# Placement of the PE warm-keeping filler matmuls in the recurrent chunk loop of an RNN plus mixture-of-experts kernel

A Trainium2 kernel in raw Bass, reviewed for correctness before it was run.

## The reference

~~~python
import numpy as np
import jax
import jax.numpy as jnp
def _softmax(x, axis=-1):
    return jax.nn.softmax(x, axis=axis)
def _gelu(x):
    return jax.nn.gelu(x, approximate=True)
def _silu(x):
    return jax.nn.silu(x)
def _sigmoid(x):
    return jax.nn.sigmoid(x)
def _layernorm(x, axis=-1, eps=1e-05):
    m = jnp.mean(x, axis=axis, keepdims=True)
    v = jnp.var(x, axis=axis, keepdims=True)
    return (x - m) / jnp.sqrt(v + eps)
def _scatter_add(tgt, idx, src, axis=0):
    return tgt.at[idx].add(src)
def _segment_sum(src, seg, n):
    return jax.ops.segment_sum(src, seg, n)
kernel_name = 'mk_adaln_ffn_d1_seqx_r8_8eb6b4'
def setup_inputs(seed: int=0):
    np.random.seed(seed)
    _w = jnp.asarray
    def _rec_inputs():
        import jax
        import jax.numpy as jnp
        _rk = jax.random.key(seed)
        x = -0.0003929 + 0.9999 * jax.random.normal(jax.random.fold_in(_rk, 1), (2, 512, 128), jnp.float32)
        _lenS = 512 - jax.random.randint(jax.random.fold_in(_rk, 7), (2,), 0, max(1, 512 // 4) + 1, jnp.int32)
        _lenS2 = 512 - jax.random.randint(jax.random.fold_in(_rk, 8), (2,), 0, max(1, 512 // 4) + 1, jnp.int32)
        cond_1024 = 0.00513981 + 1.0024 * jax.random.normal(jax.random.fold_in(_rk, 11), (2, 128), jnp.float32)
        return (x, cond_1024)
    x, cond_1024 = _rec_inputs()
    def _L0_cond_setup():
        import jax, jax.numpy as jnp
        import numpy as np
        key = jax.random.key(seed)
        k1, k2, k3, k4 = jax.random.split(key, 4)
        B, L, D = (32, 64, 128)
        scale = 1.0 / np.sqrt(D)
        return {'x': jax.random.normal(k1, (B, L, D), dtype=jnp.float32), 'h0': jax.random.normal(k2, (B, D), dtype=jnp.float32), 'Wx': jax.random.normal(k3, (D, D), dtype=jnp.float32) * scale, 'Wh': jax.random.normal(k4, (D, D), dtype=jnp.float32) * scale}
    _L0_cond_all = _L0_cond_setup()
    _L0_cond_in = {k: v for k, v in _L0_cond_all.items() if k in ('Wx', 'Wh')}
    del _L0_cond_all
    def _L0_ffn_setup():
        import jax, jax.numpy as jnp
        import numpy as np
        DIM = 128
        NUM_EXPERTS = 8
        EXPERT_DIM = 384
        B, S = (1, 256)
        key = jax.random.key(seed)
        ks = jax.random.split(key, 7)
        sd = 0.02
        x = jax.random.normal(ks[0], (B, S, DIM), dtype=jnp.float32)
        Wr = jax.random.normal(ks[1], (DIM, NUM_EXPERTS), dtype=jnp.float32) * sd
        br = jnp.zeros((NUM_EXPERTS,), dtype=jnp.float32)
        W1 = jax.random.normal(ks[2], (NUM_EXPERTS, DIM, EXPERT_DIM), dtype=jnp.float32) * sd
        b1 = jnp.zeros((NUM_EXPERTS, EXPERT_DIM), dtype=jnp.float32)
        W2 = jax.random.normal(ks[3], (NUM_EXPERTS, EXPERT_DIM, DIM), dtype=jnp.float32) * sd
        b2 = jnp.zeros((NUM_EXPERTS, DIM), dtype=jnp.float32)
        return {'x': x, 'Wr': Wr, 'br': br, 'W1': W1, 'b1': b1, 'W2': W2, 'b2': b2}
    _L0_ffn_all = _L0_ffn_setup()
    _L0_ffn_in = {k: v for k, v in _L0_ffn_all.items() if k in ('Wr', 'br', 'W1', 'b1', 'W2', 'b2')}
    del _L0_ffn_all
    return {'x': x, 'cond_1024': cond_1024, 'L0_cond_Wx': _L0_cond_in['Wx'], 'L0_cond_Wh': _L0_cond_in['Wh'], 'L0_ffn_Wr': _L0_ffn_in['Wr'], 'L0_ffn_br': _L0_ffn_in['br'], 'L0_ffn_W1': _L0_ffn_in['W1'], 'L0_ffn_b1': _L0_ffn_in['b1'], 'L0_ffn_W2': _L0_ffn_in['W2'], 'L0_ffn_b2': _L0_ffn_in['b2']}
def reference(x, cond_1024, L0_cond_Wx, L0_cond_Wh, L0_ffn_Wr, L0_ffn_br, L0_ffn_W1, L0_ffn_b1, L0_ffn_W2, L0_ffn_b2):
    import jax
    import jax.numpy as jnp
    def _L0_cond_ref(x, h0, Wx, Wh):
        import jax, jax.numpy as jnp
        import numpy as np
        xp = jnp.einsum('bld,de->ble', x, Wx)
        def step(h, xt):
            h_new = jnp.tanh(xt + h @ Wh)
            return (h_new, h_new)
        _, hs = jax.lax.scan(step, h0, jnp.swapaxes(xp, 0, 1))
        return jnp.swapaxes(hs, 0, 1)
    def _L0_ffn_ref(x, Wr, br, W1, b1, W2, b2):
        import jax, jax.numpy as jnp
        import numpy as np
        DIM = 128
        NUM_EXPERTS = 8
        EXPERT_DIM = 384
        B, S = (1, 256)
        router_logits = x @ Wr + br
        expert_idx = jnp.argmax(router_logits, axis=-1)
        onehot = jax.nn.one_hot(expert_idx, NUM_EXPERTS, dtype=x.dtype)
        h = jax.nn.gelu(jnp.einsum('bsd,edh->bseh', x, W1) + b1, approximate=False)
        y = jnp.einsum('bseh,ehd->bsed', h, W2) + b2
        out = jnp.einsum('bsed,bse->bsd', y, onehot)
        return out
    x = x + _L0_ffn_ref(_L0_cond_ref(x, cond_1024, L0_cond_Wx, L0_cond_Wh), L0_ffn_Wr, L0_ffn_br, L0_ffn_W1, L0_ffn_b1, L0_ffn_W2, L0_ffn_b2)
    return x
_drawn_inputs = setup_inputs
def setup_inputs(seed=0):
    import zlib
    import numpy as np
    out = dict(_drawn_inputs(seed))
    spreads = {'L0_ffn_br': (0.0, 0.1), 'L0_ffn_b1': (0.0, 0.399), 'L0_ffn_b2': (0.0, 0.1)}
    factors = {'cond_1024': 8.0}
    for name, (base, spread) in spreads.items():
        noise = np.random.default_rng([zlib.crc32(name.encode()), seed]).standard_normal(out[name].shape)
        drawn = base * np.exp(spread * noise) if base else spread * noise
        out[name] = jnp.asarray(drawn.astype(out[name].dtype))
    for name, factor in factors.items():
        out[name] = (out[name] * factor).astype(out[name].dtype)
    return out
~~~

## The kernel before

This version passed the check below.

~~~python
import concourse.bass as bass
from concourse import mybir
from concourse.alu_op_type import AluOpType as ALU
from contextlib import ExitStack
F32 = mybir.dt.float32
BF16 = mybir.dt.bfloat16
F16 = mybir.dt.float16
ACT = mybir.ActivationFunctionType
B, T, D = 2, 512, 128
E, H = 8, 384
KB = H // 128
C = 32
N = B * C
NCH = T // C
UP = 2.0 ** 10
S_MASK = 2
S_HM = S_MASK + 2
S_MM = S_HM + 3
ROOM = 8
MM1 = KB * E + KB
MM2 = KB * E + 1
def passes_before(n):
    return 4 * n - 3 * min(n // (E + 1), KB)
def slot_of(n):
    return S_MM + passes_before(n) // ROOM
S_GELU = [slot_of((k + 1) * (E + 1) - 1) + 1 for k in range(KB)]
S_TURN, S_STORE = 1, 2
S_XT, S_XP = 3, (4, 5)
S_XT0, S_XP0 = C - 6, (C - 4, C - 3)
S_W1 = 6
B_STEPS = [S_W1 + 5 + 3 * i for i in range(6)]
assert S_W1 + 3 * E < C
assert slot_of(MM1 + MM2 - 1) < C
assert S_GELU[KB - 1] + 2 < slot_of(MM1 + (KB - 1) * E)
def build(nc, x, cond, Wx, Wh, Wr, br, W1, b1, W2, b2, out):
    ctx = ExitStack()
    with ctx:
        def sb(name, shape, dt=F32):
            return ctx.enter_context(nc.sbuf_tensor(name, shape, dt))
        def ps(name, shape, dt=F32):
            return ctx.enter_context(nc.psum_tensor(name, shape, dt))
        def sem(name):
            return ctx.enter_context(nc.semaphore(name))
        x_sb = sb("x_sb", [N, NCH, D])
        cond_sb = sb("cond_sb", [B, D])
        Wx_sb = sb("Wx_sb", [D, D])
        Wh_sb = sb("Wh_sb", [D, D])
        Wr_sb = sb("Wr_sb", [D, E])
        br_sb = sb("br_sb", [N, E])
        W1_sb = sb("W1_sb", [D, E, H])
        W2_sb = sb("W2_sb", [128, E, KB, D])
        b_sb = sb("b_sb", [128, H + D])
        Wh_up = sb("Wh_up", [D, D])
        Wh_rest = sb("Wh_rest", [D, D])
        Wh_part = sb("Wh_part", [D, 3, D], BF16)
        Wh_16 = sb("Wh_16", [D, D], F16)
        Wr_up = sb("Wr_up", [D, E])
        Wr_rest = sb("Wr_rest", [D, E])
        Wr_part = sb("Wr_part", [D, 3, E], BF16)
        Wr_16 = sb("Wr_16", [D, E], F16)
        br_up = sb("br_up", [N, E])
        W1_rest = sb("W1_rest", [D, E, H])
        W1_part = sb("W1_part", [D, 3, E, H], BF16)
        W1_16 = sb("W1_16", [D, E, H], F16)
        W2_rest = sb("W2_rest", [128, E, KB, D])
        W2_part = sb("W2_part", [128, 3, E, KB, D], BF16)
        W2_16 = sb("W2_16", [128, E, KB, D], F16)
        b_rest = sb("b_rest", [128, H + D])
        b_part = sb("b_part", [128, H + D], BF16)
        ident = sb("ident", [128, 128])
        ident16 = sb("ident16", [128, 128], BF16)
        desc = sb("desc", [N, E])
        x_stage = sb("x_stage", [N, 2, D])
        xT = sb("xT", [D, 2, N])
        h0_up = sb("h0_up", [D, B])
        hi = sb("hi", [D, 2, B, C], F16)
        lo = sb("lo", [D, 2, B, C], F16)
        extreme = sb("extreme", [128, 1 + KB])
        logit = sb("logit", [N, E])
        top = sb("top", [N, 1])
        cand = sb("cand", [N, E])
        first = sb("first", [N, 1])
        onehot = sb("onehot", [128, 4, 32], BF16)
        onehotT = sb("onehotT", [128, N], BF16)
        mask_up = sb("mask_up", [128, E, N], F16)
        mask_one = sb("mask_one", [128, E, N], F16)
        hm_hi = sb("hm_hi", [D, E, N], F16)
        hm_lo = sb("hm_lo", [D, E, N], F16)
        g = sb("g", [128, KB, N])
        g_hi = sb("g_hi", [128, KB, N], F16)
        g_lo = sb("g_lo", [128, KB, N], F16)
        gm_hi = sb("gm_hi", [128, KB, E, N], F16)
        gm_lo = sb("gm_lo", [128, KB, E, N], F16)
        yT = sb("yT", [D, N])
        y_sb = sb("y_sb", [N, 2, D])
        pre = ps("pre", [128, 2, 512])
        state = ps("state", [128, 256, B])
        mask = ps("mask", [128, E, N])
        z = ps("z", [128, 2, 512])
        y = ps("y", [128, 4, 128])
        small = ps("small", [128, 4, 128])
        x0_loaded = sem("x0_loaded")
        x_loaded = sem("x_loaded")
        cond_loaded = sem("cond_loaded")
        wx_loaded = sem("wx_loaded")
        wh_loaded = sem("wh_loaded")
        wr_loaded = sem("wr_loaded")
        w1_loaded = sem("w1_loaded")
        w2_loaded = sem("w2_loaded")
        w2_first_loaded = sem("w2_first_loaded")
        b_loaded = sem("b_loaded")
        ident_zeroed = sem("ident_zeroed")
        ident_ready = sem("ident_ready")
        ident16_ready = sem("ident16_ready")
        desc_ready = sem("desc_ready")
        pads_zeroed = sem("pads_zeroed")
        x_staged = sem("x_staged")
        xT_made = sem("xT_made")
        xT_ready = sem("xT_ready")
        projected = sem("projected")
        h0_made = sem("h0_made")
        h0_ready = sem("h0_ready")
        wh_up_ready = sem("wh_up_ready")
        wh_split = sem("wh_split")
        wh_16_ready = sem("wh_16_ready")
        wr_split = sem("wr_split")
        b_split = sem("b_split")
        w1_cast = sem("w1_cast")
        w1_rest = sem("w1_rest")
        w2_cast = sem("w2_cast")
        w2_split = sem("w2_split")
        summed = sem("summed")
        h_ready = sem("h_ready")
        lo_ready = sem("lo_ready")
        logits_made = sem("logits_made")
        route_step = sem("route_step")
        onehot_ready = sem("onehot_ready")
        onehotT_made = sem("onehotT_made")
        onehotT_ready = sem("onehotT_ready")
        mask_made = sem("mask_made")
        mask_up_ready = sem("mask_up_ready")
        mask_one_ready = sem("mask_one_ready")
        hm_ready = sem("hm_ready")
        z_made = sem("z_made")
        g_ready = sem("g_ready")
        g_lo_ready = sem("g_lo_ready")
        gm_ready = sem("gm_ready")
        y_made = sem("y_made")
        yT_ready = sem("yT_ready")
        y_turned = sem("y_turned")
        y_ready = sem("y_ready")
        stored = [sem(f"stored_{q}") for q in range(2)]
        block = ctx.enter_context(nc.Block())
        def columns(buf, q, s):
            if buf is pre:
                return pre[:, q, s:s + C + 1:C]
            return buf[:, q, :, s]
        def before(q, s):
            return (q, s - 1) if s else (1 - q, C - 1)
        @block.sync
        def _(sp):
            sp.dma_start(x_sb[0:C, 0, :], x[0, 0:C, :]).then_inc(x0_loaded, 16)
            sp.dma_start(Wx_sb[:, :], Wx).then_inc(wx_loaded, 16)
            sp.wait_ge(pads_zeroed, 2)
            sp.dma_start(W1_sb[:, :, :], W1.rearrange("e d h -> d e h")).then_inc(w1_loaded, 16)
            for i in range(3):
                sp.dma_start(b_sb[32 * i:32 * i + E, 0:H], b1).then_inc(b_loaded, 16)
                sp.dma_start(b_sb[32 * i:32 * i + E, H:H + D], b2).then_inc(b_loaded, 16)
            for b in range(B):
                sp.dma_start(x_sb[b * C:(b + 1) * C, 1:NCH, :],
                             x[b, C:T, :].rearrange("(c s) d -> s c d", s=C)).then_inc(x_loaded, 16)
            sp.dma_start(W2_sb[:, :, :, :].rearrange("p e k d -> p (e k) d"),
                         W2.rearrange("e (k p) d -> p (e k) d", p=128)).then_inc(w2_loaded, 16)
            def store(c, q):
                sp.wait_ge(y_ready, c + 1)
                for b in range(B):
                    sp.dma_start(out[b, bass.ds(c * C, C), :],
                                 y_sb[b * C:(b + 1) * C, q, :]).then_inc(stored[q], 16)
            with sp.Fori(0, NCH // 2) as pair:
                for q in range(2):
                    store(2 * pair + q, q)
            for q in range(2):
                sp.wait_ge(stored[q], 16 * B * (NCH // 2))
        @block.gpsimd
        def _(pool):
            def stage_x(c, q):
                pool.wait_ge(xT_made, c - 1)
                nc.gpsimd.tensor_copy(x_stage[:, q, :], x_sb[:, c, :]).then_inc(x_staged, 1)
            def split_w2(k):
                w, rest = W2_sb[:, :, k, :], W2_rest[:, :, k, :]
                nc.gpsimd.tensor_tensor(rest, w, W2_part[:, 0, :, k, :], ALU.subtract).then_inc(w2_split, 1)
                pool.wait_ge(w2_split, 3 * k + 1)
                nc.gpsimd.tensor_copy(W2_part[:, 1, :, k, :], rest).then_inc(w2_split, 1)
                pool.wait_ge(w2_split, 3 * k + 2)
                nc.gpsimd.tensor_tensor(W2_part[:, 2, :, k, :], rest, W2_part[:, 1, :, k, :], ALU.subtract)\
                  .then_inc(w2_split, 1)
            pool.dma_start(cond_sb[:, :], cond).then_inc(cond_loaded, 16)
            nc.gpsimd.memset(ident[:, :], 0.0).then_inc(ident_zeroed, 1)
            nc.gpsimd.memset(b_sb[:, :], 0.0).then_inc(pads_zeroed, 1)
            nc.gpsimd.memset(onehot[:, :, :], 0.0).then_inc(pads_zeroed, 1)
            pool.wait_ge(ident_zeroed, 1)
            nc.gpsimd.affine_select(out=ident[:, :], in_=ident[:, :], compare_op=ALU.not_equal, fill=1.0,
                                    base=0, pattern=[[-1, 128]], channel_multiplier=1).then_inc(ident_ready, 1)
            for e in range(E):
                last = nc.gpsimd.memset(desc[:, e:e + 1], float(E - e))
            last.then_inc(desc_ready, 1)
            pool.dma_start(Wr_sb[:, :], Wr).then_inc(wr_loaded, 16)
            pool.dma_start(br_sb[:, :], br.rearrange("(o e) -> o e", o=1).to_broadcast([N, E])).then_inc(wr_loaded, 16)
            pool.dma_start(W2_part[:, 0, :, :, :].rearrange("p e k d -> p (e k) d"),
                           W2.rearrange("e (k p) d -> p (e k) d", p=128)).then_inc(w2_first_loaded, 16)
            pool.wait_ge(wr_loaded, 32)
            nc.gpsimd.tensor_scalar(Wr_up[:, :], Wr_sb[:, :], UP, None, ALU.mult).then_inc(wr_split, 1)
            nc.gpsimd.tensor_scalar(br_up[:, :], br_sb[:, :], UP, None, ALU.mult).then_inc(wr_split, 1)
            nc.gpsimd.tensor_copy(Wr_16[:, :], Wr_sb[:, :]).then_inc(wr_split, 1)
            pool.wait_ge(wr_split, 3)
            nc.gpsimd.tensor_copy(Wr_part[:, 0, :], Wr_up[:, :]).then_inc(wr_split, 1)
            pool.wait_ge(wr_split, 4)
            nc.gpsimd.tensor_tensor(Wr_rest[:, :], Wr_up[:, :], Wr_part[:, 0, :], ALU.subtract).then_inc(wr_split, 1)
            pool.wait_ge(wr_split, 5)
            nc.gpsimd.tensor_copy(Wr_part[:, 1, :], Wr_rest[:, :]).then_inc(wr_split, 1)
            pool.wait_ge(wr_split, 6)
            nc.gpsimd.tensor_tensor(Wr_part[:, 2, :], Wr_rest[:, :], Wr_part[:, 1, :], ALU.subtract)\
              .then_inc(wr_split, 1)
            pool.wait_ge(x_loaded, 16 * B)
            nc.gpsimd.tensor_copy(x_stage[:, 1, :], x_sb[:, 1, :]).then_inc(x_staged, 1)
            pool.wait_ge(w2_loaded, 16)
            pool.wait_ge(w2_first_loaded, 16)
            split_w2(0)
            stage_x(2, 0)
            split_w2(1)
            stage_x(3, 1)
            split_w2(2)
            with pool.Fori(2, NCH // 2) as pair:
                for q in range(2):
                    stage_x(2 * pair + q, q)
        @block.scalar
        def _(act):
            def step(t, q, s):
                act.wait_ge(summed, t + 1)
                nc.scalar.activation(columns(hi, q, s), columns(pre, q, s), ACT.Tanh, scale=1 / UP)
                nc.scalar.activation(state[:, 0, :], columns(pre, q, s), ACT.Tanh, scale=1 / UP).then_inc(h_ready, 1)
            def ffn_slot(c, s):
                if s == S_MASK + 1:
                    act.wait_ge(mask_made, c + 1)
                    nc.scalar.mul(mask_up[:, :, :], mask[:, :, :], UP).then_inc(mask_up_ready, 1)
                for k in range(KB):
                    if s == S_GELU[k]:
                        act.wait_ge(z_made, KB * c + k + 1)
                        nc.scalar.activation(g_hi[:, k, :], z[:, k % 2, 0:N], ACT.Gelu, scale=1 / UP)
                        nc.scalar.activation(g[:, k, :], z[:, k % 2, 0:N], ACT.Gelu, scale=1 / UP)\
                          .then_inc(g_ready, 1)
            def take_y(c):
                act.wait_ge(y_made, c + 1)
                nc.scalar.mul(yT[:, :], y[:, 0, 0:N], 1 / UP).then_inc(yT_ready, 1)
            def cast_w1(e, i):
                if i == 0:
                    nc.scalar.copy(W1_part[:, 0, e, :], W1_sb[:, e, :]).then_inc(w1_cast, 1)
                elif i == 1:
                    nc.scalar.copy(W1_16[:, e, :], W1_sb[:, e, :]).then_inc(w1_cast, 1)
                else:
                    act.wait_ge(w1_rest, 2 * e + 1)
                    nc.scalar.copy(W1_part[:, 1, e, :], W1_rest[:, e, :]).then_inc(w1_cast, 1)
            def cast_w2(k, experts):
                nc.scalar.copy(W2_16[:, experts, k, :], W2_sb[:, experts, k, :]).then_inc(w2_cast, 1)
            act.dma_start(x_sb[C:2 * C, 0, :], x[1, 0:C, :]).then_inc(x0_loaded, 16)
            act.dma_start(Wh_sb[:, :], Wh).then_inc(wh_loaded, 16)
            act.wait_ge(ident_ready, 1)
            nc.scalar.activation(yT[:, 0:1], ident[:, 0:1], ACT.Gelu)
            act.wait_ge(wh_loaded, 16)
            nc.scalar.copy(Wh_16[:, :], Wh_sb[:, :]).then_inc(wh_16_ready, 1)
            def chunk(c, q, residual=True):
                for s in range(C):
                    step(c * C + s, q, s)
                    if s == 0 and residual:
                        take_y(c - 2)
                    ffn_slot(c - 1, s)
            for s in range(C):
                step(s, 0, s)
                e, i = divmod(s - S_W1, 3)
                if 0 <= e < E:
                    if e == 0 and i == 0:
                        act.wait_ge(w1_loaded, 16)
                    cast_w1(e, i)
            for s in range(C):
                step(C + s, 1, s)
                ffn_slot(0, s)
                k, half = divmod(s - S_HM, 2)
                if 0 <= k < KB:
                    if k == 0 and half == 0:
                        act.wait_ge(w2_loaded, 16)
                    cast_w2(k, slice(half * E // 2, (half + 1) * E // 2))
            with act.Fori(1, NCH // 2) as pair:
                for q in range(2):
                    chunk(2 * pair + q, q)
            for s in range(C):
                if s == 0:
                    take_y(NCH - 2)
                ffn_slot(NCH - 1, s)
            take_y(NCH - 1)
        @block.vector
        def _(dve):
            def low_part(out, v, v_hi, by_product):
                return nc.vector.tensor_tensor_reduce(out=out, in0=v, in1=v_hi, scale=UP, scalar=0.0,
                                                      op0=ALU.subtract, op1=ALU.max, accum_out=extreme[:, by_product:by_product + 1])
            def split_state(t, q, s):
                dve.wait_ge(h_ready, t + 1)
                low_part(columns(lo, q, s), state[:, 0, :], columns(hi, q, s), 0).then_inc(lo_ready, 1)
            def ffn_slot(c, q, s):
                chunk_hi = hi[:, q:q + 1, :, :].rearrange("p o b s -> p o (b s)").to_broadcast([D, E, N])
                chunk_lo = lo[:, q:q + 1, :, :].rearrange("p o b s -> p o (b s)").to_broadcast([D, E, N])
                if s == 0:
                    dve.wait_ge(logits_made, c + 1)
                    nc.vector.tensor_tensor_reduce(out=logit[:, :], in0=small[0:N, 0, 0:E], in1=br_up[:, :],
                                                   scale=1.0, scalar=-3.0e38, op0=ALU.add, op1=ALU.max,
                                                   accum_out=top[:, :]).then_inc(route_step, 1)
                    dve.wait_ge(route_step, 3 * c + 1)
                    nc.vector.scalar_tensor_tensor(cand[:, :], logit[:, :], top[:, 0:1], desc[:, :],
                                                   ALU.is_equal, ALU.mult).then_inc(route_step, 1)
                    dve.wait_ge(route_step, 3 * c + 2)
                    nc.vector.tensor_reduce(first[:, :], cand[:, :], mybir.AxisListType.X, ALU.max)\
                      .then_inc(route_step, 1)
                elif s == 1:
                    dve.wait_ge(route_step, 3 * c + 3)
                    nc.vector.tensor_scalar(onehot[0:N, 0:3, 0:E],
                                            cand[:, :].rearrange("p (o e) -> p o e", o=1).to_broadcast([N, 3, E]),
                                            first[:, 0:1], None, ALU.is_equal).then_inc(onehot_ready, 1)
                if s == S_HM:
                    dve.wait_ge(mask_up_ready, c + 1)
                    nc.vector.tensor_tensor(hm_hi[:, :, :], mask_up[:, :, :], chunk_hi, ALU.mult).then_inc(hm_ready, 1)
                    nc.vector.tensor_scalar(mask_one[:, :, :], mask_up[:, :, :], 1 / UP, None, ALU.mult)\
                      .then_inc(mask_one_ready, 1)
                elif s == S_HM + 1:
                    dve.wait_ge(mask_one_ready, c + 1)
                    nc.vector.tensor_tensor(hm_lo[:, :, :], mask_one[:, :, :], chunk_lo, ALU.mult).then_inc(hm_ready, 1)
                elif s == S_HM + 2:
                    dve.wait_ge(onehotT_made, c + 1)
                    nc.vector.tensor_scalar(onehotT[:, :], small[:, 1, 0:N], UP, None, ALU.mult)\
                      .then_inc(onehotT_ready, 1)
                for k in range(KB):
                    if s == S_GELU[k]:
                        dve.wait_ge(g_ready, KB * c + k + 1)
                        low_part(g_lo[:, k, :], g[:, k, :], g_hi[:, k, :], 1 + k).then_inc(g_lo_ready, 1)
                    elif s == S_GELU[k] + 1:
                        nc.vector.tensor_tensor(gm_hi[:, k, :, :], mask_up[:, :, :],
                                                g_hi[:, k:k + 1, :].to_broadcast([128, E, N]), ALU.mult)\
                          .then_inc(gm_ready, 1)
                    elif s == S_GELU[k] + 2:
                        dve.wait_ge(g_lo_ready, KB * c + k + 1)
                        nc.vector.tensor_tensor(gm_lo[:, k, :, :], mask_one[:, :, :],
                                                g_lo[:, k:k + 1, :].to_broadcast([128, E, N]), ALU.mult)\
                          .then_inc(gm_ready, 1)
            def add_residual(c, q):
                dve.wait_ge(y_turned, c + 1)
                dve.wait_ge(stored[q], (c - q) * (16 * B // 2))
                nc.vector.tensor_tensor(y_sb[:, q, :], y[0:N, 1, :], x_sb[:, c, :], ALU.add).then_inc(y_ready, 1)
            def take_xT(c, q):
                dve.wait_ge(xT_made, c + 1)
                nc.vector.tensor_scalar(xT[:, q, :], y[:, 2, 0:N], UP, None, ALU.mult).then_inc(xT_ready, 1)
            def split_w1(e, i):
                if i == 1:
                    dve.wait_ge(w1_cast, 3 * e + 1)
                    nc.vector.tensor_tensor(W1_rest[:, e, :], W1_sb[:, e, :], W1_part[:, 0, e, :], ALU.subtract)\
                      .then_inc(w1_rest, 1)
                elif i == 3:
                    dve.wait_ge(w1_cast, 3 * e + 3)
                    nc.vector.tensor_tensor(W1_part[:, 2, e, :], W1_rest[:, e, :], W1_part[:, 1, e, :], ALU.subtract)\
                      .then_inc(w1_rest, 1)
            dve.wait_ge(ident_ready, 1)
            nc.vector.tensor_copy(ident16[:, :], ident[:, :]).then_inc(ident16_ready, 1)
            take_xT(0, 0)
            dve.wait_ge(h0_made, 1)
            nc.vector.tensor_scalar(h0_up[:, :], y[:, 3, 0:B], UP, None, ALU.mult).then_inc(h0_ready, 1)
            def split(w, rest, part, done, count):
                nc.vector.tensor_scalar(part[0], w, UP, None, ALU.mult).then_inc(done, 1)
                dve.wait_ge(done, count + 1)
                nc.vector.scalar_tensor_tensor(rest, w, UP, part[0], ALU.mult, ALU.subtract).then_inc(done, 1)
                dve.wait_ge(done, count + 2)
                nc.vector.tensor_copy(part[1], rest).then_inc(done, 1)
                dve.wait_ge(done, count + 3)
                nc.vector.tensor_tensor(part[2], rest, part[1], ALU.subtract).then_inc(done, 1)
            dve.wait_ge(pads_zeroed, 2)
            dve.wait_ge(desc_ready, 1)
            dve.wait_ge(wh_loaded, 16)
            split(Wh_sb[:, :], Wh_rest[:, :], [Wh_part[:, i, :] for i in range(3)], wh_split, 0)
            def first_chunk_slot(s):
                if s == B_STEPS[0]:
                    dve.wait_ge(b_loaded, 16 * 6)
                    nc.vector.tensor_copy(b_part[:, :], b_sb[:, :]).then_inc(b_split, 1)
                elif s == B_STEPS[1]:
                    dve.wait_ge(b_split, 1)
                    nc.vector.tensor_tensor(b_rest[:, 0:H], b_sb[:, 0:H], b_part[:, 0:H], ALU.subtract)\
                      .then_inc(b_split, 1)
                elif s == B_STEPS[2]:
                    nc.vector.tensor_tensor(b_rest[:, H:H + D], b_sb[:, H:H + D], b_part[:, H:H + D],
                                            ALU.subtract).then_inc(b_split, 1)
                elif s in B_STEPS[3:5]:
                    i = B_STEPS.index(s) - 2
                    dve.wait_ge(b_split, 3)
                    nc.vector.tensor_copy(b_part[32 * i:32 * i + 32, :], b_rest[32 * i:32 * i + 32, :])\
                      .then_inc(b_split, 1)
                elif s == B_STEPS[5]:
                    dve.wait_ge(b_split, 5)
                    nc.vector.tensor_tensor(b_part[64:96, :], b_rest[64:96, :], b_part[64:96, :], ALU.subtract)\
                      .then_inc(b_split, 1)
            def chunk(c, q, residual=True, ahead=True):
                for s in range(C):
                    split_state(c * C + s, q, s)
                    ffn_slot(c - 1, 1 - q, s)
                    if s == S_STORE and residual:
                        add_residual(c - 2, q)
                    if s == S_XT and ahead:
                        take_xT(c + 1, 1 - q)
            for s in range(C):
                split_state(s, 0, s)
                for e in range(E):
                    split_w1(e, s - S_W1 - 3 * e)
                first_chunk_slot(s)
                if s == S_XT0:
                    take_xT(1, 1)
            dve.wait_ge(wr_split, 7)
            chunk(1, 1, residual=False)
            for c in range(2, NCH - 2):
                chunk(c, c % 2)
            chunk(NCH - 2, 0)
            chunk(NCH - 1, 1, ahead=False)
            for s in range(C):
                ffn_slot(NCH - 1, 1, s)
                if s == S_STORE:
                    add_residual(NCH - 2, 0)
            add_residual(NCH - 1, 1)
        @block.tensor
        def _(pe):
            def transpose_x(c, q):
                pe.wait_ge(x_staged, c)
                nc.tensor.transpose(y[:, 2, 0:N], x_stage[:, q, :], ident[0:N, 0:N]).then_inc(xT_made, 1)
            def project_x(c, q, half):
                if half == 0:
                    pe.wait_ge(xT_ready, c + 1)
                own = slice(half * D // 2, (half + 1) * D // 2)
                nc.tensor.matmul(pre[own, q, 0:N], Wx_sb[:, own], xT[:, q, :], start=True, stop=True)
            def add(out, parts, v_hi, w_16, v_lo, start, stop):
                for i in (0, 1, 2):
                    nc.tensor.matmul(out, parts[i], v_hi, start=start and i == 0, stop=False)
                return nc.tensor.matmul(out, w_16, v_lo, start=False, stop=stop)
            def step(t, q, s):
                def add_state(part, state_part):
                    return nc.tensor.matmul(columns(pre, q, s), part, state_part, start=False, stop=True,
                                            skip_group_check=True)
                pe.wait_ge(h_ready, t)
                for i in (2, 1, 0):
                    add_state(Wh_part[:, i, :], columns(hi, *before(q, s)))
                for f in range(2):
                    nc.tensor.matmul(pre[:, q, 256:320], Wh_16[:, :], Wh_16[:, 0:64], start=False, stop=True, skip_group_check=True)
                pe.wait_ge(lo_ready, t)
                add_state(Wh_16[:, :], columns(lo, *before(q, s))).then_inc(summed, 1)
            def product(c, n):
                if n < MM1:
                    k, e = divmod(n, E + 1)
                    if e == 0 and k == 0:
                        pe.wait_ge(hm_ready, 2 * (c + 1))
                    elif e == 0 and k >= 2:
                        pe.wait_ge(g_ready, KB * c + k - 1)
                    if e < E:
                        cols = slice(k * 128, (k + 1) * 128)
                        add(z[:, k % 2, 0:N], [W1_part[:, i, e, cols] for i in range(3)], hm_hi[:, e, :],
                            W1_16[:, e, cols], hm_lo[:, e, :], start=(e == 0), stop=False)
                    else:
                        if k == 0:
                            pe.wait_ge(onehotT_ready, c + 1)
                        nc.tensor.matmul(z[:, k % 2, 0:N], b_part[:, k * 128:(k + 1) * 128], onehotT[:, :],
                                         start=False, stop=True).then_inc(z_made, 1)
                else:
                    k, e = divmod(n - MM1, E)
                    if k < KB:
                        if e == 0:
                            pe.wait_ge(gm_ready, 2 * (KB * c + k + 1))
                        add(y[:, 0, 0:N], [W2_part[:, i, e, k, :] for i in range(3)], gm_hi[:, k, e, :],
                            W2_16[:, e, k, :], gm_lo[:, k, e, :], start=(k == 0 and e == 0), stop=False)
                    else:
                        nc.tensor.matmul(y[:, 0, 0:N], b_part[:, H:H + D], onehotT[:, :], start=False, stop=True)\
                          .then_inc(y_made, 1)
            def turn_y(c):
                pe.wait_ge(yT_ready, c + 1)
                nc.tensor.transpose(y[0:N, 1, :], yT[:, :], ident[:, :]).then_inc(y_turned, 1)
            def ffn_slot(c, q, s, first=False):
                if s == 0:
                    chunk_hi = hi[:, q, :, :].rearrange("p b s -> p (b s)")
                    chunk_lo = lo[:, q, :, :].rearrange("p b s -> p (b s)")
                    for i in range(3):
                        nc.tensor.matmul(small[0:N, 0, 0:E], chunk_hi, Wr_part[:, i, :], start=(i == 0), stop=False)
                    nc.tensor.matmul(small[0:N, 0, 0:E], chunk_lo, Wr_16[:, :], start=False, stop=True)\
                      .then_inc(logits_made, 1)
                if s == S_MASK:
                    pe.wait_ge(onehot_ready, c + 1)
                    for e in range(E):
                        last = nc.tensor.matmul(mask[:, e, :], onehot[:, 0, e:e + 1].to_broadcast([128, 128]),
                                                ident16[:, 0:N], start=True, stop=True)
                    last.then_inc(mask_made, 1)
                elif s == S_MASK + 1:
                    nc.tensor.matmul(small[:, 1, 0:N], onehot[:, :, :].rearrange("p i e -> p (i e)"),
                                     ident16[:, 0:N], start=True, stop=True).then_inc(onehotT_made, 1)
                elif s >= S_MM:
                    for n in range(MM1 + MM2):
                        if slot_of(n) != s:
                            continue
                        if first and n == 0:
                            pe.wait_ge(w1_cast, 3 * E)
                            pe.wait_ge(w1_rest, 2 * E)
                            pe.wait_ge(b_split, 6)
                        if first and n >= MM1 and (n - MM1) % E == 0 and (n - MM1) // E < KB:
                            pe.wait_ge(w2_cast, 2 * ((n - MM1) // E + 1))
                            pe.wait_ge(w2_split, 3 * ((n - MM1) // E + 1))
                        product(c, n)
            pe.wait_ge(ident_ready, 1)
            pe.wait_ge(x0_loaded, 16 * B)
            nc.tensor.transpose(y[:, 2, 0:N], x_sb[:, 0, :], ident[0:N, 0:N]).then_inc(xT_made, 1)
            pe.wait_ge(cond_loaded, 16)
            pe.wait_ge(xT_ready, 1)
            nc.tensor.transpose(y[:, 3, 0:B], cond_sb[:, :], ident[0:B, 0:B]).then_inc(h0_made, 1)
            pe.wait_ge(wx_loaded, 16)
            project_x(0, 0, 0)
            project_x(0, 0, 1)
            pe.wait_ge(wh_loaded, 16)
            pe.wait_ge(h0_ready, 1)
            nc.tensor.matmul(columns(pre, 0, 0), Wh_sb[:, :], h0_up[:, :], start=False, stop=True,
                             skip_group_check=True).then_inc(summed, 1)
            pe.wait_ge(wh_split, 4)
            pe.wait_ge(wh_16_ready, 1)
            def chunk(c, q, first=False, residual=True, ahead=True):
                for s in range(C):
                    step(c * C + s, q, s)
                    for f in range(0):
                        nc.tensor.matmul(pre[:, 1-q, 256:320], Wh_16[:, :], Wh_16[:, 0:64], start=False, stop=True, skip_group_check=True)
                    if s == 0 and first:
                        pe.wait_ge(wr_split, 7)
                    ffn_slot(c - 1, 1 - q, s, first)
                    if s == S_TURN and residual:
                        turn_y(c - 2)
                    if ahead:
                        if s == S_XT:
                            if residual:
                                pe.wait_ge(y_ready, c - 1)
                            transpose_x(c + 1, 1 - q)
                        elif s in S_XP:
                            project_x(c + 1, 1 - q, S_XP.index(s))
            for s in range(C):
                if s:
                    step(s, 0, s)
                if s == S_XT0:
                    transpose_x(1, 1)
                elif s in S_XP0:
                    project_x(1, 1, S_XP0.index(s))
            chunk(1, 1, first=True, residual=False)
            for c in range(2, NCH - 2):
                chunk(c, c % 2)
            chunk(NCH - 2, 0)
            chunk(NCH - 1, 1, ahead=False)
            pe.wait_ge(lo_ready, T)
            for s in range(C):
                ffn_slot(NCH - 1, 1, s)
                if s == S_TURN:
                    turn_y(NCH - 2)
            turn_y(NCH - 1)
_INS = ["x", "cond_1024", "L0_cond_Wx", "L0_cond_Wh", "L0_ffn_Wr", "L0_ffn_br", "L0_ffn_W1", "L0_ffn_b1",
        "L0_ffn_W2", "L0_ffn_b2"]
_OUTS = [((B, T, D), "float32")]
def kernel(**inputs):
    import numpy as _np
    import concourse.bacc as _bacc
    from concourse import mybir as _mybir
    from concourse.bass_utils import run_bass_kernel_spmd as _run
    nc = _bacc.Bacc("TRN2", target_bir_lowering=False, num_devices=1)
    arrays, args = {}, []
    for name in _INS:
        a = _np.ascontiguousarray(inputs[name])
        arrays[f"in_{name}_dram"] = a
        args.append(nc.dram_tensor(f"in_{name}_dram", a.shape, _mybir.dt.from_np(a.dtype), kind="ExternalInput").ap())
    for i, (shape, dtype) in enumerate(_OUTS):
        dt = _mybir.dt.from_np(_np.dtype(dtype))
        args.append(nc.dram_tensor(f"out_{i}_dram", shape, dt, kind="ExternalOutput").ap())
    build(nc, *args)
    r = _run(nc, [arrays], core_ids=[0])
    got = tuple(r.results[0][f"out_{i}_dram"] for i in range(len(_OUTS)))
    return got[0]
~~~

## The change

The recurrence leaves TensorE idle while ScalarE and VectorE finish each state, most of all in the steps of a chunk that carry few feed-forward products. The change issues two 64-column filler matmuls after the feed-forward work of each such step, so that the array stays busy and its clock stays up. They write columns 256:320 of the current chunk's `pre` bank, which hold no result. An unused zero-trip loop is removed and another is left in the first chunk as a tuning point.

~~~diff
--- before.py
+++ after.py
@@ -528,13 +528,13 @@
             pe.wait_ge(wh_16_ready, 1)
             def chunk(c, q, first=False, residual=True, ahead=True):
                 for s in range(C):
                     step(c * C + s, q, s)
-                    for f in range(0):
-                        nc.tensor.matmul(pre[:, 1-q, 256:320], Wh_16[:, :], Wh_16[:, 0:64], start=False, stop=True, skip_group_check=True)
                     if s == 0 and first:
                         pe.wait_ge(wr_split, 7)
                     ffn_slot(c - 1, 1 - q, s, first)
+                    for f in range(2 if s < S_MM or s>slot_of(MM1+MM2-1) else 0):
+                        nc.tensor.matmul(pre[:, q, 256:320], Wh_16[:, :], Wh_16[:, 0:64], start=False, stop=True, skip_group_check=True)
                     if s == S_TURN and residual:
                         turn_y(c - 2)
                     if ahead:
                         if s == S_XT:
@@ -545,8 +545,10 @@
                             project_x(c + 1, 1 - q, S_XP.index(s))
             for s in range(C):
                 if s:
                     step(s, 0, s)
+                    for f in range(0):
+                        nc.tensor.matmul(pre[:, 1, 256:320], Wh_16[:, :], Wh_16[:, 0:64], start=False, stop=True, skip_group_check=True)
                 if s == S_XT0:
                     transpose_x(1, 1)
                 elif s in S_XP0:
                     project_x(1, 1, S_XP0.index(s))
~~~

## The check

The check is the build for the chip, then a run in the instruction-level simulator with its race detector on. The run must end, and the outputs must be finite and agree with the reference within bounds. The ways it can end:

A. it passes
B. a data race: two accesses to the same memory (SBUF, PSUM or DRAM) that nothing orders, a PSUM bank conflict among them
C. a semaphore race: a wait that different increments can meet, or an increment or clear that is not ordered with a wait and can change what the wait sees
D. deadlock or hang: instructions wait on each other for ever, whether the build finds the cycle, the simulator stops, or the run times out
E. NaN or inf turns up in an output or on the way
F. wrong values: finite, but they differ from the reference by more than the check allows
G. a read of memory that was never written or still holds another tile's data, or an access out of bounds
H. the build refuses the kernel: no space, an operand or instruction that the hardware rules do not allow, or a check of the builder such as low-precision accumulation
I. the chip stops the program with an error

## The review, before the run

**What changes at run time.** The removed loop was `range(0)`, and so is the one added to the first chunk, so neither emits anything. The live change is the pair of matmuls into `pre[:, q, 256:320]` after `ffn_slot`, under `s < S_MM or s>slot_of(MM1+MM2-1)`. `S_MM` is 7. For n = 51, `passes_before` is 204 − 9 = 195, so the last slot is 7 + 24 = 31 and the second condition never holds. The fillers therefore run at s = 0..6 in chunks 1..15, which is 7 × 15 × 2 = 210 matmuls.

**Least trusted place: bank `pre[:, q]`.** `pre` is `[128, 2, 512]` fp32, so each q is exactly one 2 KiB bank. A filler has M = 128 and touches all four quadrants of it.
- The other party is ScalarE. After `act.wait_ge(summed, t + 1)` it runs two Tanh activations that read `columns(pre, q, s)`, in the same bank and on all partitions.
- PE raises `summed` on the last matmul of `step`, so ScalarE's reads start just as PE moves on to `ffn_slot` and the fillers. PE next waits for those reads at `pe.wait_ge(h_ready, t)` of the following step, after the fillers.

**Could something inside `ffn_slot` order them?**
- s = 0: four logit matmuls and no wait, apart from `wr_split` in the first chunk, which says nothing about ScalarE's step.
- s = 1: nothing at all, so the fillers follow `summed` directly.
- s = 2: `onehot_ready`. VectorE raises it in slot 1 after `split_state` of step 1, so it proves the step 1 reads are done, not those of step 2.
- s = 3: one matmul and no wait.
- s = 4, 5, 6: no product, so no wait. `S_XT` and `S_XP` work comes after the fillers.

No slot orders the filler write against the Tanh reads. The first case is chunk 1, s = 0, t = 32, bank 1.

The columns are disjoint (256:320 against s and s + 32), so no value is overwritten. The Trainium skill's PSUM page still counts a TensorE write beside a ScalarE read in one bank and quadrant as a collision, disjoint columns included.

The rest of the code is ordered by bank. `pe.wait_ge(y_ready, c - 1)` stands before a transpose into `y[:, 2]` while the residual reads `y[:, 1]`. `xT_ready` is awaited before the write to `y[:, 3]`. `state` is padded to a whole bank. No unordered same-bank pair was found in the earlier version.

**Contrast with the older fillers.** Those inside `step` lie between `pe.wait_ge(h_ready, t)` and the increment of `summed`, when ScalarE is out of the bank. The removed form named bank `1-q`, which ScalarE does not read during the chunk. The new form has neither protection.

**Checked and safe.**
- Semaphores: the fillers carry no increment or wait, so counts and progress are unchanged.
- Accumulation: `start=False` leaves the bits of columns 0:64 alone. `project_x` uses `start=True` in each chunk, so filler sums restart and stay finite.
- Uninitialised reads: `Wh_16` is ready by `wh_16_ready`, and nobody reads columns 256:320.
- `project_x(c + 1, 1 - q, ...)` targets the other bank.
- Operands, dtypes and `skip_group_check` match the filler already accepted in `step`.
- Numerics of real outputs: same matmuls in the same order.

**Chances.** A 5%, B 91%, C 1%, D 0.5%, E 0.5%, F 0.5%, G 0.5%, H 0.5%, I 0.5%.

Forecast: B

## The result

The version failed with a data race.

~~~text
PsumBankConflict: PSUM bank conflict (core 0): Activation READ(pre) and the earlier PE WRITE(pre) both use PSUM bank 1, partitions 0-31, and nothing orders them: the earlier instruction is PE instruction #206 and engine Activation is only synchronized with PE instructions through #200. Two engines may not access one 2048-byte PSUM bank within the same 32-partition quadrant at the same time, reads included and whether or not their bytes overlap (here partitions 0-127 on PE and 0-127 on Activation): the bank is one single-ported RAM per partition and the hardware does not arbitrate. On trn2 the NEFF runs to completion and NRT reports TRAINIUM_NC_ERROR_TYPE_PSUM_COLLISION (NRT_EXEC_COMPLETED_WITH_ERR, code 1004), a colliding read can return corrupted data and a colliding Activation or DVE write is mostly dropped; measured for every pairing of a PE write, an Activation read or write and a DVE read or write in one block, clean across quadrants and across banks. Order the two with a semaphore wait, or put them on different banks. (neuron-cc's scheduler fences such pairs, in a pass concourse does not run; Tile serializes the accesses to each PSUM bank.)
Prior Instruction I-2764 :  PE Matmult out=[dt.float32@pre_set+768:[[1024, 128], [1, 64]]] in=[dt.float16@Wh_16_set:[[128, 128], [1, 64]], dt.float16@Wh_16_set:[[128, 128], [1, 128]]] start_tensor_calc=False stop_tensor_calc=True tile_size=(128, 128) tile_position=(0, 0) 
Current Instruction I-329 : ACT Activation wait:S[summed]>=33 out=[dt.float16@hi_set+64:[[128, 128], [32, 2]]] in=[dt.float32@pre_set+512:[[1024, 128], [32, 2]], 0, 0.0009765625, 0] func=ActivationFunctionType.Tanh 
  F
~~~

## The repair

A later version passed the same check. Against the failing version:

~~~diff
--- before.py
+++ after.py
@@ -533,7 +533,7 @@
                         pe.wait_ge(wr_split, 7)
                     ffn_slot(c - 1, 1 - q, s, first)
                     for f in range(2 if s < S_MM or s>slot_of(MM1+MM2-1) else 0):
-                        nc.tensor.matmul(pre[:, q, 256:320], Wh_16[:, :], Wh_16[:, 0:64], start=False, stop=True, skip_group_check=True)
+                        nc.tensor.matmul(pre[:, 1-q, 256:320], Wh_16[:, :], Wh_16[:, 0:64], start=False, stop=True, skip_group_check=True)
                     if s == S_TURN and residual:
                         turn_y(c - 2)
                     if ahead:
@@ -547,7 +547,7 @@
                 if s:
                     step(s, 0, s)
                     for f in range(0):
-                        nc.tensor.matmul(pre[:, 1, 256:320], Wh_16[:, :], Wh_16[:, 0:64], start=False, stop=True, skip_group_check=True)
+                        nc.tensor.matmul(pre[:, 1, 256:320], Wh_16[:, :], Wh_16[:, 0:64], start=s<=S_XP0[0], stop=True, skip_group_check=True)
                 if s == S_XT0:
                     transpose_x(1, 1)
                 elif s in S_XP0:
~~~

## Which parts matter

Each of these was run through the same check:

- only the part of the repair at lines 536 to 536 (from `nc.tensor.matmul(pre[:, q, 256:320], Wh_16[:, :], Wh_16[:, 0:64], star`) of the failing version: passed the check
- only the part of the repair at lines 550 to 550 (from `nc.tensor.matmul(pre[:, 1, 256:320], Wh_16[:, :], Wh_16[:, 0:64], star`) of the failing version: failed with a data race, as before

## Why

**The fault.** The lines are these, after `ffn_slot` in the `chunk` of the tensor block:

`for f in range(2 if s < S_MM or s>slot_of(MM1+MM2-1) else 0):`
`nc.tensor.matmul(pre[:, q, 256:320], Wh_16[:, :], Wh_16[:, 0:64], ...)`

They write the bank of the chunk in progress, after `step` has already handed that bank to ScalarE. The last matmul of `step` carries `.then_inc(summed, 1)`. ScalarE's `act.wait_ge(summed, t + 1)` is then free to pass, and two Tanh activations read `columns(pre, q, s)`. PE does not wait for those reads until `pe.wait_ge(h_ready, t)` of the next step, which comes after the fillers.

**The message, counted out.** One PE instruction is counted per matmul or transpose, starting from 1.
- Before the first loop: two transposes, two `project_x` matmuls and the `h0_up` matmul make 5.
- Steps 1 to 31 issue six matmuls each (three parts, two fillers, one `lo`), 186 in all, which gives 191.
- `transpose_x(1, 1)` and its two projections bring the count to 194.
- `step(32, 1, 0)` issues six more. Its last one, which raises `summed`, is #200.
- The router logits of chunk 0 are #201 to #204, and the two new fillers are #205 and #206.

The tool says that Activation is synchronized with PE only through #200 and that the conflicting write is #206. That is the second filler of chunk 1, s = 0.

The operands agree. `S[summed]>=33` is t = 32. The read at `pre_set+512` is bank 1, column 0. The write at `pre_set+768` is bank 1, column 256. The columns are disjoint, but the bank and the partitions are the same.

**The repair.** The runs of parts decide. Line 536 alone, with `pre[:, 1-q, 256:320]`, passes. Line 550 alone fails as before.

Line 536 cures the conflict. Of the two `pre` banks, ScalarE reads only `pre[:, q]` in chunk c. Its last read of the other bank belongs to the last step of chunk c − 1. The `pe.wait_ge(h_ready, t)` that opens `step(c * C, q, 0)` proves that read done before any filler of chunk c. ScalarE returns to bank `1-q` only after the first `summed` of chunk c + 1, which PE raises after all these fillers.

PE's own writes there are `project_x(c + 1, 1 - q, ...)` at s = 4 and 5. They come from the same engine and write columns 0:64. Fillers with `start=False` do not clear the bits of those columns, so the projection is kept.

Line 550 sits inside `for f in range(0):`, which emits nothing, so its new `start=` argument has no effect. The fillers inside `step` are not involved: they run after `h_ready` is awaited and before `summed` is raised.

**Not settled.** The tool reports one pair. By the code, the failing form lacks an order at every s from 0 to 6 of chunks 1 to 15, but no run lists the others. Whether the fillers save time is not shown. Giving line 550 a non-zero trip count was not run.

## On a chip

It can do harm on a chip: the Trainium skill's PSUM page measured a TensorE write beside a ScalarE read in one bank and quadrant, disjoint columns included, as raising `PSUM_COLLISION` (status 1004), with colliding reads mostly returning wrong data. Here the reads feed the recurrent state, so a corrupted one would carry into later steps. That the two overlap in time in this kernel is likely, since both follow the same `summed` increment, but no chip run of it is shown.

## The review in hindsight

The review named the fault, the letter and the first place where it occurs: "The first case is chunk 1, s = 0, t = 32, bank 1", which matches `S[summed]>=33` and the read at `pre_set+512`.

The deciding step was to ask what PE knows of ScalarE between two events: the `summed` increment at the end of `step`, and the `h_ready` wait at the start of the next one. The review then went through slots 0 to 6 for any wait in `ffn_slot` that might close that gap. It did not stop at the disjoint columns, but judged the pair by bank and quadrant.

The check at s = 2 was careful. `onehot_ready` does order PE after some ScalarE reads, but those of step 1, not of step 2.

The contrast with the removed loop also pointed at the cure, since "The removed form named bank `1-q`" is the index that the repair restores. No real flaw shows.

## What to carry to other kernels

When a filler or warm-up matmul is moved, find the semaphore increment that hands its PSUM bank to another engine and the wait that hands it back, and see whether the new place lies between them. Unused columns give no protection, because the conflict is per bank and 32-partition quadrant. In a double-buffered bank pair, check which index the other engine is reading at that point of the loop: here changing `q` to `1-q` was the whole cure. An edit to the body of a `range(0)` loop emits no instruction, so the cause or cure of a race must be sought elsewhere.
